# Third PSUM bank for the U/Z projection pairs, with the projection and value schedules re-spread over the moves and end-of-pass scaling moved to the Vector engine

A Trainium2 kernel in raw Bass, reviewed for correctness before it was run.

## The reference

~~~python
import numpy as np
import jax
import jax.numpy as jnp
def _softmax(x, axis=-1):
    return jax.nn.softmax(x, axis=axis)
def _gelu(x):
    return jax.nn.gelu(x, approximate=True)
def _silu(x):
    return jax.nn.silu(x)
def _sigmoid(x):
    return jax.nn.sigmoid(x)
def _layernorm(x, axis=-1, eps=1e-05):
    m = jnp.mean(x, axis=axis, keepdims=True)
    v = jnp.var(x, axis=axis, keepdims=True)
    return (x - m) / jnp.sqrt(v + eps)
def _scatter_add(tgt, idx, src, axis=0):
    return tgt.at[idx].add(src)
def _segment_sum(src, seg, n):
    return jax.ops.segment_sum(src, seg, n)
kernel_name = 'mk_prb_d1_jaxref_r8_68d156'
def setup_inputs(seed: int=0):
    np.random.seed(seed)
    _w = jnp.asarray
    def _L0_attn_setup():
        import jax, jax.numpy as jnp
        import numpy as np
        EPS = 1e-06
        def rms(z):
            return z / jnp.sqrt(jnp.mean(z * z, axis=-1, keepdims=True) + EPS)
        def polar_orthogonal(W, iters=12):
            X = W / (jnp.linalg.norm(W) + 1e-08)
            def body(X, _):
                Xn = 1.5 * X - 0.5 * (X @ X.T @ X)
                return (Xn, None)
            X, _ = jax.lax.scan(body, X, None, length=iters)
            return X
        def _reference_tuple_inner(x, Wq, Wv, Wc, identity, W_lh, W_rh):
            B, T, C = x.shape
            O_lh = polar_orthogonal(W_lh)
            O_rh = polar_orthogonal(W_rh)
            q = jnp.einsum('btc,dc->btd', x, Wq)
            v = jnp.einsum('btc,dc->btd', x, Wv)
            def step(h, q_t):
                h_new = rms(h @ O_lh.T + q_t @ O_rh.T)
                return (h_new, h_new)
            h0 = jnp.broadcast_to(identity, (B, C))
            _, qs = jax.lax.scan(step, h0, jnp.swapaxes(q, 0, 1))
            qs = jnp.swapaxes(qs, 0, 1)
            Y = jnp.einsum('btc,dc->btd', qs * v, Wc)
            return (Y, qs)
        key = jax.random.key(seed)
        ks = jax.random.split(key, 8)
        B, T, C = (4, 512, 128)
        s = 1.0 / np.sqrt(C)
        x = jax.random.normal(ks[0], (B, T, C), dtype=jnp.float32)
        Wq = jax.random.normal(ks[1], (C, C), dtype=jnp.float32) * s
        Wv = jax.random.normal(ks[2], (C, C), dtype=jnp.float32) * s
        Wc = jax.random.normal(ks[3], (C, C), dtype=jnp.float32) * s
        identity = jax.random.uniform(ks[4], (C,), dtype=jnp.float32)
        W_lh = jax.random.normal(ks[5], (C, C), dtype=jnp.float32) * s
        W_rh = jax.random.normal(ks[6], (C, C), dtype=jnp.float32) * s
        return {'x': x, 'Wq': Wq, 'Wv': Wv, 'Wc': Wc, 'identity': identity, 'W_lh': W_lh, 'W_rh': W_rh}
    _L0_attn_in = _L0_attn_setup()
    def _L0_ffn_setup():
        import jax, jax.numpy as jnp
        import numpy as np
        INPUT_SIZE = 128
        OUTPUT_SIZE = 128
        key = jax.random.key(seed)
        kx, kt, kp, ktn, kpn = jax.random.split(key, 5)
        x = jax.random.normal(kx, (8, 256, INPUT_SIZE), dtype=jnp.float32)
        theta = jax.random.normal(kt, (INPUT_SIZE, OUTPUT_SIZE), dtype=jnp.float32) * 0.02
        phi = jax.random.normal(kp, (INPUT_SIZE, OUTPUT_SIZE), dtype=jnp.float32) * 0.02
        theta_noise = jax.random.normal(ktn, (INPUT_SIZE, OUTPUT_SIZE), dtype=jnp.float32) * 0.01
        phi_noise = jax.random.normal(kpn, (INPUT_SIZE, OUTPUT_SIZE), dtype=jnp.float32) * 0.01
        return {'x': x, 'theta': theta, 'phi': phi, 'theta_noise': theta_noise, 'phi_noise': phi_noise}
    _L0_ffn_in = _L0_ffn_setup()
    _d = {'L0_attn_x': _L0_attn_in['x'], 'L0_attn_Wq': _L0_attn_in['Wq'], 'L0_attn_Wv': _L0_attn_in['Wv'], 'L0_attn_Wc': _L0_attn_in['Wc'], 'L0_attn_identity': _L0_attn_in['identity'], 'L0_attn_W_lh': _L0_attn_in['W_lh'], 'L0_attn_W_rh': _L0_attn_in['W_rh'], 'L0_ffn_theta': _L0_ffn_in['theta'], 'L0_ffn_phi': _L0_ffn_in['phi'], 'L0_ffn_theta_noise': _L0_ffn_in['theta_noise'], 'L0_ffn_phi_noise': _L0_ffn_in['phi_noise']}
    _x0 = _d['L0_attn_x']
    _d['L0_attn_x'] = jax.random.normal(jax.random.fold_in(jax.random.key(seed), 1), (8, 512, 128), dtype=_x0.dtype)
    del _x0
    return _d
def reference(L0_attn_x, L0_attn_Wq, L0_attn_Wv, L0_attn_Wc, L0_attn_identity, L0_attn_W_lh, L0_attn_W_rh, L0_ffn_theta, L0_ffn_phi, L0_ffn_theta_noise, L0_ffn_phi_noise):
    def _L0_attn_ref(x, Wq, Wv, Wc, identity, W_lh, W_rh):
        import jax, jax.numpy as jnp
        import numpy as np
        EPS = 1e-06
        def rms(z):
            return z / jnp.sqrt(jnp.mean(z * z, axis=-1, keepdims=True) + EPS)
        def polar_orthogonal(W, iters=12):
            X = W / (jnp.linalg.norm(W) + 1e-08)
            def body(X, _):
                Xn = 1.5 * X - 0.5 * (X @ X.T @ X)
                return (Xn, None)
            X, _ = jax.lax.scan(body, X, None, length=iters)
            return X
        def _reference_tuple_inner(x, Wq, Wv, Wc, identity, W_lh, W_rh):
            B, T, C = x.shape
            O_lh = polar_orthogonal(W_lh)
            O_rh = polar_orthogonal(W_rh)
            q = jnp.einsum('btc,dc->btd', x, Wq)
            v = jnp.einsum('btc,dc->btd', x, Wv)
            def step(h, q_t):
                h_new = rms(h @ O_lh.T + q_t @ O_rh.T)
                return (h_new, h_new)
            h0 = jnp.broadcast_to(identity, (B, C))
            _, qs = jax.lax.scan(step, h0, jnp.swapaxes(q, 0, 1))
            qs = jnp.swapaxes(qs, 0, 1)
            Y = jnp.einsum('btc,dc->btd', qs * v, Wc)
            return (Y, qs)
        return _reference_tuple_inner(x, Wq, Wv, Wc, identity, W_lh, W_rh)[0]
    def _L0_ffn_ref(x, theta, phi, theta_noise, phi_noise):
        import jax, jax.numpy as jnp
        import numpy as np
        INPUT_SIZE = 128
        OUTPUT_SIZE = 128
        real = jnp.einsum('bti,io->bto', x, jnp.cos(theta + theta_noise))
        imag = jnp.einsum('bti,io->bto', x, jnp.sin(phi + phi_noise))
        return jnp.sqrt(real * real + imag * imag)
    x = L0_attn_x
    xn = _layernorm(x, axis=-1)
    x = x + _L0_attn_ref(xn, L0_attn_Wq, L0_attn_Wv, L0_attn_Wc, L0_attn_identity, L0_attn_W_lh, L0_attn_W_rh) + _L0_ffn_ref(xn, L0_ffn_theta, L0_ffn_phi, L0_ffn_theta_noise, L0_ffn_phi_noise)
    return x
_drawn_inputs = setup_inputs
def setup_inputs(seed=0):
    import zlib
    import numpy as np
    out = dict(_drawn_inputs(seed))
    spreads = {}
    factors = {'L0_attn_identity': 4.661, 'L0_ffn_theta': 8.0, 'L0_ffn_theta_noise': 8.0}
    for name, (base, spread) in spreads.items():
        noise = np.random.default_rng([zlib.crc32(name.encode()), seed]).standard_normal(out[name].shape)
        drawn = base * np.exp(spread * noise) if base else spread * noise
        out[name] = jnp.asarray(drawn.astype(out[name].dtype))
    for name, factor in factors.items():
        out[name] = (out[name] * factor).astype(out[name].dtype)
    return out
~~~

## The kernel before

This version passed the check below.

Parts that the change does not touch are left out, as marked.

~~~python
from contextlib import ExitStack
import math
import concourse.bass as bass
from concourse import mybir
ALU = mybir.AluOpType
ACT = mybir.ActivationFunctionType
F32 = mybir.dt.float32
BF16 = mybir.dt.bfloat16
I32 = mybir.dt.int32
LN_EPS = 1e-5
RMS_EPS = 1e-6
NORM_EPS = 1e-8
POLAR_ITERS = 12
STEPS = 32
FIRST = 25
GUESS_PASSES = 2
TOL = 2e-5
TWO_PI_A = 6.28125
TWO_PI_B = 0.0019350051879882812
TWO_PI_C = 2.0 * math.pi - TWO_PI_A - TWO_PI_B
ROUND = 12582912.0
SIN_MAX = 3.1415925
LN_ITER = 1
def bass_layer(nc, x, Wq, Wv, Wc, identity, W_lh, W_rh, theta, phi, theta_noise, phi_noise, out):
    B, T, C = x.shape
    P = C
    NCHUNK = T // STEPS
    BANK = 512
    BT = BANK // P
    BATCHES = STEPS // BT
    STORES = (4, 8, 12, 16, 20, 24, 28, 30, 32)
    assert P == 128 and B * NCHUNK == P and FIRST % 2 == 1
    E = P + 1
    PITCH = P + 2
    EPS_COL = math.sqrt(RMS_EPS * C)
    MOVES = [(j, p) for p in range(GUESS_PASSES + 1) for j in range(0 if p else FIRST + 1, STEPS, 2)]
    LAST = len(MOVES)
    GUESSES = LAST - STEPS // 2
    def step_of(s):
        return MOVES[s - 1][0] + 1 if s else FIRST
    def ends_pass(s):
        return s > 0 and step_of(s) == STEPS - 1
    def bounds_before(s):
        return sum(ends_pass(i) for i in range(s))
    CHECK = bounds_before(LAST)
    FIRST_PAIR = FIRST // 2
    PAIRS = [*range(FIRST_PAIR + 1, STEPS // 2), *range(FIRST_PAIR + 1)]
    def uz(j):
        return (j // 2) * 3 + (2 if j % 2 else 0)
    def pair_width(q):
        return 2 if q == FIRST_PAIR else 3
    PAIRS_A = {0: (1, 2, 3), 1: (5, 6), 2: (8, 9)}
    PAIRS_B = {0: (4,), 1: (7,), 2: (10,), 3: (11,), 4: (12,), 5: (13,), 6: (14,), 7: (15,)}
    FFN_A = {m: m - 3 for m in range(3, 3 + STEPS // 2)}
    V_A = {10: 2, 11: 4, 12: 6, 13: 8, 14: 10}
    V_B = {8: 0, 9: 1, 10: 3, 11: 5, 12: 7, 13: 9, 14: 11, 15: 12, 16: 13, 17: 14, 18: 15}
    assert GUESSES == 19
    ctx = ExitStack()
    with ctx:
        def sb(name, shape, dt=F32):
            return ctx.enter_context(nc.sbuf_tensor(name, shape, dt))
        def sem(name):
            return ctx.enter_context(nc.semaphore(name))
        bank = [ctx.enter_context(nc.psum_tensor(f"bank{i}", [P, BANK], F32)) for i in range(8)]
        X = sb("X", [P, STEPS, C])
        XN = sb("XN", [P, STEPS, C])
        XF = sb("XF", [P, STEPS, C])
        OUT = sb("OUT", [P, STEPS, C])
        XNT = sb("XNT", [P, STEPS * P])
        VT = sb("VT", [P, STEPS * P])
        UZ = sb("UZ", [P, STEPS // 2 * 3, PITCH])
        W = sb("W", [P, PITCH])
        WMID = sb("WMID", [P, PITCH])
        WT = [sb(f"WT{i}", [P, P]) for i in range(2)]
        WTM = [sb(f"WTM{i}", [P, P]) for i in range(2)]
        EDGE = [sb(f"EDGE{i}", [P, B, NCHUNK]) for i in range(2)]
        DIAG = sb("DIAG", [P, P])
        SQE = sb("SQE", [P, PITCH])
        SQM = sb("SQM", [P, PITCH])
        SSE = sb("SSE", [P, 2])
        SSM = sb("SSM", [P, 1])
        RT = sb("RT", [P, STEPS])
        RINV = sb("RINV", [P, STEPS])
        EINV = sb("EINV", [P, 1])
        EINV2 = sb("EINV2", [P, 1])
        REND = sb("REND", [P, 1])
        RSTART = sb("RSTART", [P, 1])
        SHIFTED = sb("SHIFTED", [P, P])
        E0COL = sb("E0COL", [P, 1])
        PV = sb("PV", [P, 4, P])
        DIFF = sb("DIFF", [P, P])
        DIFF2 = sb("DIFF2", [P, P])
        SIZE2 = sb("SIZE2", [P, P])
        MINUS_TOL2 = sb("MINUS_TOL2", [P, 1])
        SAMES = sb("SAMES", [1, P])
        SAME = sb("SAME", [1, 1])
        FLAG = sb("FLAG", [1, 2], I32)
        STATS = sb("STATS", [P, STEPS, 6])
        MV = sb("MV", [P, STEPS, 2])
        SD = sb("SD", [P, STEPS])
        RSTD = sb("RSTD", [P, STEPS])
        SHIFT = sb("SHIFT", [P, STEPS])
        WQ = sb("WQ", [P, P])
        WV = sb("WV", [P, P])
        WC = sb("WC", [P, P])
        WVT = sb("WVT", [P, P])
        WCT = sb("WCT", [P, P])
        MNT = sb("MNT", [P, 2, P])
        M = sb("M", [P, P])
        O2T = sb("O2T", [P, P])
        OL = sb("OL", [P, P])
        WP = [sb(f"WP{m}", [P, P]) for m in range(2)]
        PX = [sb(f"PX{m}", [P, P]) for m in range(2)]
        PXT = [[sb(f"PXT{m}_{par}", [P, P]) for m in range(2)] for par in range(2)]
        PP = [sb(f"PP{m}", [P, P]) for m in range(2)]
        SSW = sb("SSW", [P, 2])
        NRM = sb("NRM", [P, 2])
        NRE = sb("NRE", [P, 2])
        NRI = sb("NRI", [P, 2])
        ROOT_OF_ONE = sb("ROOT_OF_ONE", [P, 2])
        H0 = sb("H0", [P, 1])
        IDENT = sb("IDENT", [P, P])
        IDENT15 = sb("IDENT15", [P, P])
        ONES = sb("ONES", [P, P])
        ONES16 = sb("ONES16", [P, P], BF16)
        EPS_LN = sb("EPS_LN", [P, 1])
        ANG = sb("ANG", [P, 2, P])
        NOISE = sb("NOISE", [P, 2, P])
        TURN = sb("TURN", [P, 2, P])
        CS = sb("CS", [P, 2 * P])
        FSQ = sb("FSQ", [P, 2, 2, 2 * P])
        FS = sb("FS", [P, 2, 2, P])
        FR = sb("FR", [P, 2, 2, P])
# ... lines 134 to 147 left out
        S = {n: sem(n) for n in names}
# ... lines 149 to 157 left out
        OT = PXT[POLAR_ITERS % 2]
        GRAM, NEXT, NEXTT, PRE = bank[0:2], bank[2:4], bank[4:6], bank[6:8]
        YB, PB, TB, FILL = bank[0:4]
        FB, PJ = bank[4:6], bank[6:8]
        OUT_BANKS, TM = bank[4:7], bank[7]
        def split(ap):
            return ap.rearrange("p (b k) -> p b k", b=B)
        def edge_new(buf):
            return buf[:, :, 1:NCHUNK]
        def edge(buf):
            return buf[:, :, :].rearrange("p b k -> p (b k)")
        def ends(ap):
# ... lines 170 to 174 left out
        def stationary(s):
            return edge(EDGE[bounds_before(s) % 2]) if ends_pass(s) else WT[s % 2][:, :]
        def norm_of(s):
            return RSTART[:, 0:1] if ends_pass(s) else RT[:, step_of(s):step_of(s) + 1]
        block = ctx.enter_context(nc.Block())
        @block.sync
        def _(sp):
# ... lines 182 to 187 left out
            for first, last in zip((0, *STORES), STORES):
                sp.wait_ge(S["out_done"], last)
                sp.dma_start(out_view[:, first:last, :], OUT[:, first:last, :]).then_inc(S["stored"], 16)
            sp.wait_ge(S["stored"], 16 * len(STORES))
            sp.wait_ge(S["flag_ready"], 1)
            more = sp.value_load(FLAG[0:1, 0:1], min_val=0, max_val=1)
            with sp.If(more > 0):
                sp.wait_ge(S["redo_out"], (NCHUNK - 1) * STEPS)
                sp.dma_start(out_view, OUT[:, :, :]).then_inc(S["stored"], 16)
                sp.wait_ge(S["stored"], 16 * (len(STORES) + 1))
            sp.end_ifs()
        def further_passes(eng, starts, one_step):
# ... lines 200 to 210 left out
        def _(pool):
            pool.memset(IDENT[:, :], 0.0).then_inc(S["ident_ready"], 1)
            pool.wait_ge(S["ident_ready"], 1)
            pool.affine_select(out=IDENT[:, :], in_=IDENT[:, :], compare_op=ALU.not_equal, fill=1.0, base=0,
                               pattern=[[-1, P]], channel_multiplier=1).then_inc(S["ident_ready"], 1)
            for src, dst in ((theta, ANG[:, 0, :]), (phi, ANG[:, 1, :]),
                             (theta_noise, NOISE[:, 0, :]), (phi_noise, NOISE[:, 1, :])):
                pool.dma_start(dst, src).then_inc(S["ang_loaded"], 16)
            pool.dma_start(H0[:, :], identity.rearrange("(c a) -> c a", a=1)).then_inc(S["h0_loaded"], 16)
            for b in range(BATCHES):
                pool.wait_ge(S["rstd_done"], b + 1)
                for t in (b * BT, b * BT + 3):
                    pool.tensor_scalar(XN[:, t, :], X[:, t, :], MV[:, t, 0:1], RSTD[:, t:t + 1],
                                       ALU.subtract, ALU.mult).then_inc(S["xn_pool"], 1)
            def end_scaled(e):
                pool.wait_ge(einv_ready, e + 1)
                pool.tensor_scalar(DIAG[:, :], IDENT[:, :], EINV[:, 0:1], None, ALU.mult).then_inc(diag_ready, 1)
            def ffn_sum(f):
                pool.wait_ge(S["ffn_sq"], f + 1)
                if f >= 2:
                    pool.wait_ge(S["ffn_root"], f - 1)
                pool.tensor_tensor(FS[:, f % 2, :, :], FSQ[:, f % 2, :, 0:P], FSQ[:, f % 2, :, P:2 * P],
                                   ALU.add).then_inc(S["ffn_sum"], 1)
            def ffn_added(f):
                pool.wait_ge(S["ffn_root"], f + 1)
                pool.tensor_tensor(XF[:, 2 * f:2 * f + 2, :], X[:, 2 * f:2 * f + 2, :], FR[:, f % 2, :, :],
                                   ALU.add).then_inc(S["xf_done"], 1)
            end_scaled(0)
            for f in range(STEPS // 2):
                if f == FFN_A[GUESSES - 1]:
                    end_scaled(1)
                ffn_sum(f)
                if f:
                    ffn_added(f - 1)
            ffn_added(STEPS // 2 - 1)
            pool.wait_ge(wt_ready, GUESSES + 1)
            pool.tensor_tensor(SIZE2[:, :], edge(EDGE[(CHECK + 1) % 2]), edge(EDGE[(CHECK + 1) % 2]),
                               ALU.mult).then_inc(S["size2_done"], 1)
            pool.wait_ge(S["v_copied"], BATCHES)
            for j in range(STEPS):
                m = GUESSES + j // 2
                if j % 2:
                    pool.wait_ge(wt_ready, m + 2)
                    wt = WT[(m + 1) % 2]
                else:
                    pool.wait_ge(wtm_ready, j // 2 + 1)
                    wt = WTM[m % 2]
                if j >= 4:
                    pool.wait_ge(S["y_done"], j - 3)
                pool.tensor_tensor(PV[:, j % 4, :], VT[:, tile(j)], wt[:, :], ALU.mult).then_inc(S["pv_done"], 1)
            def again(p, j):
                pool.wait_ge(S["redo_wt"], redone(p, j) + 1)
                pool.tensor_tensor(PV[:, 0, :], VT[:, tile(j)], WT[0][:, :], ALU.mult).then_inc(S["redo_pv"], 1)
            further_passes(pool, lambda: None, again)
        @block.scalar
        def _(act):
            act.dma_start(WP[1][:, :], W_rh).then_inc(S["wp_loaded"], 16)
            act.wait_ge(S["ones_ready"], 1)
            act.activation(ROOT_OF_ONE[:, 0:1], ONES[:, 0:1], ACT.Sqrt)
            act.wait_ge(S["polar_tot"], 1)
            act.activation(NRM[:, :], PRE[0][:, 0:2], ACT.Sqrt).then_inc(S["polar_nrm"], 1)
            def rows_normalised(b, k):
                if 0 <= b < BATCHES:
# ... lines 274 to 308 left out
            act.copy(M[:, :], GRAM[1][:, 0:P]).then_inc(S["m_copied"], 1)
            act.wait_ge(S["o2_done"], 1)
            act.copy(O2T[:, :], NEXT[1][:, 0:P]).then_inc(S["o2_copied"], 1)
            xt_copied(BATCHES - 1)
            def root_of_state(s):
                act.wait_ge(ss_ready, s + 1)
                if not ends_pass(s) or s == LAST:
                    j = step_of(s)
                    act.activation(RT[:, j:j + 1], SSE[:, s % 2:s % 2 + 1], ACT.Sqrt,
                                   scale=1.0 / C).then_inc(r_ready, 1)
                    return
                e = bounds_before(s)
                act.wait_ge(einv_ready, e + 1)
                act.activation(REND[:, :], SSE[:, s % 2:s % 2 + 1], ACT.Sqrt,
                               scale=EINV2[:, 0:1]).then_inc(rend_ready, 1)
                act.wait_ge(S["e0_placed"], 1)
                act.wait_ge(shifted, e + 1)
                act.activation(RSTART[:, :], FILL[:, P:P + 1], ACT.Identity,
                               bias=E0COL[:, 0:1]).then_inc(r_ready, 1)
            def norm_of_state(s):
                if s == 0:
                    act.wait_ge(S["u_first_copied"], 1)
                else:
                    act.wait_ge(w_ready, s)
                act.activation(SQE[:, 0:E], state(s)[:, 0:E], ACT.Square,
                               accum_out=SSE[:, s % 2:s % 2 + 1]).then_inc(ss_ready, 1)
                root_of_state(s)
            def pair_copied(i):
                q = PAIRS[i]
                n = pair_width(q)
                act.wait_ge(S["uz_done"], i + 1)
                act.copy(UZ[:, uz(2 * q):uz(2 * q) + n, 0:P],
                         PJ[i % 2][:, 0:n * P].rearrange("p (a c) -> p a c", a=n)).then_inc(S["uz_copied"], 1)
            def v_copied(b):
                act.wait_ge(S["v_done"], 2 * b + 2)
                act.copy(VT[:, b * BANK:(b + 1) * BANK], PJ[b % 2][:, :]).then_inc(S["v_copied"], 1)
            def ffn_squared(f):
                act.wait_ge(S["ffn_done"], f + 1)
                if f >= 2:
                    act.wait_ge(S["ffn_sum"], f - 1)
                act.activation(FSQ[:, f % 2, :, :], FB[f % 2][:, :].rearrange("p (a c) -> p a c", a=2),
                               ACT.Square).then_inc(S["ffn_sq"], 1)
            def ffn_root(f):
                act.wait_ge(S["ffn_sum"], f + 1)
                if f >= 2:
# ... lines 354 to 357 left out
            for m in range(LAST):
                j = MOVES[m][0]
                if m < GUESSES:
                    act.wait_ge(ssm_ready, m + 1)
                else:
                    act.wait_ge(mid_ready, m + 1)
                    act.activation(SQM[:, 0:E], WMID[:, 0:E], ACT.Square, accum_out=SSM[:, 0:1]).then_inc(ssm_ready, 1)
                    act.wait_ge(ssm_ready, m + 1)
                act.activation(RT[:, j:j + 1], SSM[:, 0:1], ACT.Sqrt, scale=1.0 / C).then_inc(rm_ready, 1)
                norm_of_state(m + 1)
                for i in (*PAIRS_A.get(m, ()), *PAIRS_B.get(m, ())):
                    pair_copied(i)
                if m in FFN_A:
                    ffn_squared(FFN_A[m])
                if m - 1 in FFN_A:
                    ffn_root(FFN_A[m - 1])
                for i in (V_A.get(m, 0), V_B.get(m, 0)):
                    if i % 2:
                        v_copied(i // 2)
            def again(p, j):
                act.wait_ge(S["redo_w"], redone(p, j) + 1)
                act.activation(SQE[:, 0:E], W[:, 0:E], ACT.Square, accum_out=SSE[:, 0:1]).then_inc(S["redo_ss"], 1)
                act.wait_ge(S["redo_ss"], redone(p, j) + 1)
                act.activation(RT[:, j:j + 1], SSE[:, 0:1], ACT.Sqrt, scale=1.0 / C).then_inc(S["redo_r"], 1)
            further_passes(act, lambda: None, again)
        @block.vector
        def _(dve):
# ... lines 385 to 388 left out
            for b in (YB, PB):
                dve.memset(b[:, P:E], 0.0).then_inc(S["eps_ready"], 1)
            dve.memset(UZ[:, :, P:E], EPS_COL).then_inc(S["eps_ready"], 1)
            for i in range(2):
                dve.memset(EDGE[i][:, :, 0:1], 0.0).then_inc(S["edge_init"], 1)
            dve.wait_ge(S["ident_ready"], 2)
            dve.tensor_scalar(IDENT15[:, :], IDENT[:, :], 1.5, None, ALU.mult).then_inc(S["id15_ready"], 1)
            dve.wait_ge(S["wp_loaded"], 2 * 16)
            for m in range(2):
# ... lines 398 to 400 left out
            dve.wait_ge(S["polar_nrm"], 1)
            dve.tensor_scalar(NRE[:, :], NRM[:, :], NORM_EPS, None, ALU.add).then_inc(S["polar_nre"], 1)
            dve.wait_ge(S["polar_nre"], 1)
            dve.reciprocal(NRI[:, :], NRE[:, :]).then_inc(S["polar_inv"], 1)
            dve.wait_ge(S["polar_inv"], 1)
            dve.wait_ge(S["wp_transposed"], 1)
            for m in range(2):
                dve.tensor_scalar(PX[m][:, :], WP[m][:, :], NRI[:, m:m + 1], None,
                                  ALU.mult).then_inc(S["px_copied"], 1)
            for m in range(2):
                dve.tensor_scalar(PXT[0][m][:, :], PRE[1][:, m * P:(m + 1) * P], NRI[:, m:m + 1], None,
                                  ALU.mult).then_inc(pxt_copied[m], 1)
            def angles_sum():
                dve.wait_ge(S["ang_loaded"], 4 * 16)
                dve.tensor_tensor(ANG[:, :, :], ANG[:, :, :], NOISE[:, :, :], ALU.add).then_inc(S["ang_sum"], 1)
            def angles_shifted():
                dve.wait_ge(S["ang_sum"], 1)
                dve.tensor_scalar(ANG[:, 0, :], ANG[:, 0, :], math.pi / 2, None, ALU.add).then_inc(S["ang_sum"], 1)
            def turns():
                dve.wait_ge(S["ang_sum"], 2)
                dve.tensor_scalar(TURN[:, :, :], ANG[:, :, :], 0.5 / math.pi, ROUND, ALU.mult,
                                  ALU.add).then_inc(S["turn_a"], 1)
            def turns_rounded():
                dve.wait_ge(S["turn_a"], 1)
                dve.tensor_scalar(TURN[:, :, :], TURN[:, :, :], ROUND, None, ALU.subtract).then_inc(S["turn_b"], 1)
            def turns_off(n, part):
                dve.wait_ge(S["turn_b"], 1)
                if n:
                    dve.wait_ge(S["turn_c"], n)
                dve.scalar_tensor_tensor(out=ANG[:, :, :], in0=TURN[:, :, :], scalar=-part, in1=ANG[:, :, :],
                                         op0=ALU.mult, op1=ALU.add).then_inc(S["turn_c"], 1)
            def angles_clipped():
                dve.wait_ge(S["turn_c"], 3)
# ... lines 434 to 441 left out
            def place_shift():
                dve.memset(SHIFTED[:, :], 0.0).then_inc(S["shift_placed"], 1)
                dve.wait_ge(S["shift_placed"], 1)
                dve.tensor_copy(split(SHIFTED[:, :])[:, :, 1:NCHUNK],
                                ends(IDENT[:, :])).then_inc(S["shift_placed"], 1)
            def place_e0():
                dve.tensor_reduce(E0COL[:, :], split(IDENT[:, :])[:, :, 0], mybir.AxisListType.X,
# ... lines 449 to 468 left out
            def rows_normalised(b):
                if 0 <= b < BATCHES:
                    dve.wait_ge(S["rstd_done"], b + 1)
                    t = b * BT + 1
                    dve.scalar_tensor_tensor(out=SHIFT[:, t:t + 2], in0=MV[:, t:t + 2, 0], scalar=-1.0,
                                             in1=RSTD[:, t:t + 2], op0=ALU.mult,
                                             op1=ALU.mult).then_inc(S["shift_done"], 1)
            dve.wait_ge(S["id15_ready"], 1)
            for it in range(POLAR_ITERS):
                for m in range(2):
                    dve.wait_ge(S["gram_done"], it * 2 + m + 1)
                    dve.scalar_tensor_tensor(out=PP[m][:, :], in0=GRAM[m][:, 0:P], scalar=-0.5,
                                             in1=IDENT15[:, :], op0=ALU.mult, op1=ALU.add).then_inc(S["pp_done"], 1)
                    if it and m == 0 or it == POLAR_ITERS - 1:
                        dve.wait_ge(S["px_transposed"], it * 2 - 1 + m)
# ... lines 484 to 516 left out
            dve.wait_ge(S["nt_done"], 1)
            dve.tensor_copy(MNT[:, 1, :], GRAM[1][:, 0:P]).then_inc(S["nt_copied"], 1)
            def transposed(s):
                dve.wait_ge(t_done, s + 1)
                if ends_pass(s):
                    dve.wait_ge(S["h0_placed"], 2)
                    dve.tensor_copy(edge_new(EDGE[bounds_before(s) % 2]), ends(TB[:, 0:P])).then_inc(wt_ready, 1)
                else:
                    if s >= GUESSES + 3:
                        dve.wait_ge(S["pv_done"], step_of(s) - 3)
                    dve.tensor_copy(WT[s % 2][:, :], TB[:, 0:P]).then_inc(wt_ready, 1)
            def end_prepared(s):
                j = step_of(s)
                dve.wait_ge(r_ready, s + 1)
                dve.reciprocal(EINV[:, :], RT[:, j:j + 1])
                dve.reciprocal(EINV2[:, :], SSE[:, s % 2:s % 2 + 1]).then_inc(einv_ready, 1)
            def mid(m, j):
                dve.wait_ge(S["eps_ready"], 3)
                dve.wait_ge(S["uz_copied"], min(m, len(PAIRS) - 1) + 1)
                dve.wait_ge(r_ready, m + 1)
                dve.wait_ge(y1_done, m + 1)
                dve.scalar_tensor_tensor(out=WMID[:, 0:E], in0=UZ[:, uz(j), 0:E], scalar=norm_of(m),
                                         in1=YB[:, 0:E], op0=ALU.mult, op1=ALU.add).then_inc(mid_ready, 1)
            def mid_norm(m):
                dve.wait_ge(mid_ready, m + 1)
                dve.tensor_tensor_reduce(out=SQM[:, 0:E], in0=WMID[:, 0:E], in1=WMID[:, 0:E], scale=1.0,
                                         scalar=0.0, op0=ALU.mult, op1=ALU.add,
                                         accum_out=SSM[:, 0:1]).then_inc(ssm_ready, 1)
            def second(m, j):
                dve.wait_ge(y2_done, m + 1)
                dve.scalar_tensor_tensor(out=PB[:, 0:P], in0=UZ[:, uz(j) + 1, 0:P], scalar=norm_of(m),
                                         in1=PB[:, 0:P], op0=ALU.mult, op1=ALU.add).then_inc(pre_ready, 1)
            def end(m, j):
                dve.wait_ge(pre_ready, m + 1)
                dve.wait_ge(rm_ready, m + 1)
                dve.scalar_tensor_tensor(out=W[:, 0:E], in0=UZ[:, uz(j + 1), 0:E], scalar=RT[:, j:j + 1],
                                         in1=PB[:, 0:E], op0=ALU.mult, op1=ALU.add).then_inc(w_ready, 1)
            def mid_transposed(m, j):
                dve.wait_ge(tm_done, j // 2 + 1)
# ... lines 556 to 558 left out
            def inverses(m, j):
                dve.wait_ge(rm_ready, m + 1)
                dve.wait_ge(r_ready, m + 2)
                dve.reciprocal(RINV[:, j:j + 2], RT[:, j:j + 2]).then_inc(S["rinv_done"], 1)
            def written(j):
                dve.wait_ge(S["xf_done"], j // 2 + 1)
                dve.wait_ge(S["rinv_done"], j // 2 + 1)
                dve.wait_ge(S["y_done"], j + 1)
                dve.scalar_tensor_tensor(out=OUT[:, j, :], in0=OUT_BANKS[j % 3][:, 0:P], scalar=RINV[:, j:j + 1],
                                         in1=XF[:, j, :], op0=ALU.mult, op1=ALU.add).then_inc(S["out_done"], 1)
            transposed(0)
            for m in range(GUESSES):
                j = MOVES[m][0]
                mid(m, j)
                mid_norm(m)
                second(m, j)
                if ends_pass(m + 1):
                    end_prepared(m)
                end(m, j)
                transposed(m + 1)
            for m in range(GUESSES, LAST):
                j = MOVES[m][0]
                mid(m, j)
                second(m, j)
                mid_transposed(m, j)
                end(m, j)
                if j:
                    written(j - 1)
                if m + 1 < LAST:
                    transposed(m + 1)
                else:
                    dve.wait_ge(t_done, LAST + 1)
                    dve.wait_ge(S["pv_done"], STEPS - 4)
                    dve.tensor_copy(WT[LAST % 2][:, :], TB[:, 0:P]).then_inc(wt_ready, 1)
                    dve.wait_ge(S["rinv_done"], STEPS // 2 - 1)
                    dve.tensor_scalar(DIAG[:, :], IDENT[:, :], RINV[:, STEPS - 3:STEPS - 2], None,
                                      ALU.mult).then_inc(diag_ready, 1)
                inverses(m, j)
                written(j)
            written(STEPS - 1)
            dve.wait_ge(t_done, LAST + 2)
            dve.tensor_copy(edge_new(EDGE[CHECK % 2]), ends(TB[:, 0:P])).then_inc(S["edges"], 1)
            dve.wait_ge(S["edges"], 1)
            dve.tensor_tensor(DIFF[:, :], edge(EDGE[CHECK % 2]), edge(EDGE[(CHECK + 1) % 2]),
                              ALU.subtract).then_inc(S["diff_done"], 1)
            dve.wait_ge(S["diff_done"], 1)
            dve.tensor_tensor(DIFF2[:, :], DIFF[:, :], DIFF[:, :], ALU.mult).then_inc(S["diff2_done"], 1)
            dve.wait_ge(S["same_tot"], 1)
            dve.tensor_scalar(SAMES[:, :], YB[0:1, 0:P], 0.0, None, ALU.is_le, ALU.add,
                              accum_out=SAME[:, :]).then_inc(S["same_row"], 1)
            dve.wait_ge(S["same_row"], 1)
            dve.tensor_scalar(FLAG[:, 0:1], SAME[:, :], P - 0.5, None, ALU.is_lt).then_inc(S["flag_ready"], 1)
            dve.wait_ge(S["stored"], 16 * len(STORES))
            def end_normalised(n):
                j = STEPS - 1
                dve.tensor_scalar(DIAG[:, :], IDENT[:, :], RINV[:, j:j + 1], None, ALU.mult).then_inc(S["redo_diag"], 1)
                dve.wait_ge(S["redo_end"], n)
                dve.tensor_copy(edge_new(EDGE[CHECK % 2]), ends(TB[:, 0:P])).then_inc(S["edges"], 1)
            def starts():
                dve.wait_ge(S["rinv_done"], STEPS // 2)
                end_normalised(1)
            def again(p, j):
                dve.wait_ge(S["redo_y"], redone(p, j) + 1)
                dve.scalar_tensor_tensor(out=W[:, 0:E], in0=UZ[:, uz(j), 0:E],
                                         scalar=RT[:, j - 1:j] if j else ONES[:, 0:1],
                                         in1=YB[:, 0:E], op0=ALU.mult, op1=ALU.add).then_inc(S["redo_w"], 1)
                dve.wait_ge(S["redo_t"], redone(p, j) + 1)
                dve.tensor_copy(WT[0][:, :], TB[:, 0:P]).then_inc(S["redo_wt"], 1)
                dve.wait_ge(S["redo_r"], redone(p, j) + 1)
                dve.reciprocal(RINV[:, j:j + 1], RT[:, j:j + 1]).then_inc(S["redo_rinv"], 1)
                dve.wait_ge(S["redo_yo"], redone(p, j) + 1)
                dve.wait_ge(S["redo_rinv"], redone(p, j) + 1)
                dve.scalar_tensor_tensor(out=OUT[:, j, :], in0=OUT_BANKS[0][:, 0:P], scalar=RINV[:, j:j + 1],
                                         in1=XF[:, j, :], op0=ALU.mult, op1=ALU.add).then_inc(S["redo_out"], 1)
                if j == STEPS - 1:
                    end_normalised(p + 1)
            further_passes(dve, starts, again)
        @block.tensor
        def _(pe):
            def keep_warm(n):
                for _ in range(n):
                    pe.matmul(bank[4][:, 0:P], ONES[:, :], ONES[:, :], start=True, stop=True)
            def fill(n):
                for _ in range(n):
                    pe.matmul(FILL[:, 0:P], ONES16[:, :], ONES16[:, :], start=True, stop=True)
# ... lines 644 to 665 left out
            for it in range(POLAR_ITERS):
# ... lines 667 to 670 left out
                if it:
                    for m in range(2):
                        pe.transpose(NEXTT[m][:, 0:P], PX[m][:, :], IDENT[:, :]).then_inc(S["px_transposed"], 1)
                if it == 1:
                    pe.wait_ge(S["w_loaded"], 3 * 16)
                    for i, w in enumerate((WV, WC)):
                        last = pe.transpose(PRE[1][:, (2 + i) * P:(3 + i) * P], w[:, :], IDENT[:, :])
                    last.then_inc(S["w_transposed"], 1)
                if it < POLAR_ITERS - 1:
# ... lines 680 to 705 left out
            def transposed(s):
                if s == 0:
                    pe.wait_ge(S["u_first_copied"], 1)
                    pe.wait_ge(S["o2_copied"], 1)
                else:
                    pe.wait_ge(w_ready, s)
                if ends_pass(s) and s < LAST:
                    e = bounds_before(s)
                    pe.wait_ge(diag_ready, e + 1)
                    pe.matmul(TB[:, 0:P], W[:, 0:P], DIAG[:, :], start=True, stop=True).then_inc(t_done, 1)
                    pe.wait_ge(S["shift_placed"], 2)
                    pe.wait_ge(rend_ready, e + 1)
                    pe.matmul(FILL[:, P:P + 1], SHIFTED[:, :], REND[:, :], start=True, stop=True).then_inc(shifted, 1)
                else:
                    pe.transpose(TB[:, 0:P], state(s)[:, 0:P], IDENT[:, :]).then_inc(t_done, 1)
            def pair(i):
                q = PAIRS[i]
                if i < 2:
                    pe.wait_ge(S["xt_copied"], BATCHES - 1 + i)
                else:
                    pe.wait_ge(S["uz_copied"], i - 1)
                pe.wait_ge(S["nt_copied"], 1)
                b = PJ[i % 2]
                last = pe.matmul(b[:, 0:2 * P], XNT[:, tile(2 * q)], MNT[:, :, :].rearrange("p a c -> p (a c)"),
                                 start=True, stop=True)
                if q != FIRST_PAIR:
                    last = pe.matmul(b[:, 2 * P:3 * P], XNT[:, tile(2 * q + 1)], MNT[:, 0, :], start=True, stop=True)
                last.then_inc(S["uz_done"], 1)
            def ffn(f):
                if f == 0:
                    pe.wait_ge(S["cs_done"], 1)
                if f >= 2:
                    pe.wait_ge(S["ffn_sq"], f - 1)
                for i in range(2):
                    last = pe.matmul(FB[f % 2][:, i * 2 * P:(i + 1) * 2 * P], XNT[:, tile(2 * f + i)], CS[:, :],
                                     start=True, stop=True)
                last.then_inc(S["ffn_done"], 1)
            def values(i):
                b, half = divmod(i, 2)
                if i == 0:
                    pe.wait_ge(S["uz_copied"], len(PAIRS))
                if half == 0 and b >= 2:
                    pe.wait_ge(S["v_copied"], b - 1)
                pe.matmul(PJ[b % 2][:, half * 2 * P:(half + 1) * 2 * P], WVT[:, :],
                          XNT[:, b * BANK + half * 2 * P:b * BANK + (half + 1) * 2 * P],
                          start=True, stop=True).then_inc(S["v_done"], 1)
# ... lines 752 to 762 left out
            for m in range(LAST):
                j = MOVES[m][0]
                pe.wait_ge(wt_ready, m + 1)
                pe.matmul(YB[:, 0:P], stationary(m), OT[0][:, :], start=True, stop=True).then_inc(y1_done, 1)
                pe.matmul(PB[:, 0:P], stationary(m), O2T[:, :], start=True, stop=True).then_inc(y2_done, 1)
                for i in PAIRS_A.get(m, ()):
                    pair(i)
                if m in FFN_A:
                    ffn(FFN_A[m])
                if m in V_A:
                    values(V_A[m])
                if m >= GUESSES:
                    if j:
                        projected(j - 1)
                        fill(3)
                    else:
                        pe.wait_ge(S["v_copied"], BATCHES)
                    pe.wait_ge(mid_ready, m + 1)
                    pe.transpose(TM[:, 0:P], WMID[:, 0:P], IDENT[:, :]).then_inc(tm_done, 1)
                    fill(3)
                transposed(m + 1)
                for i in PAIRS_B.get(m, ()):
                    pair(i)
                if m in V_B:
                    values(V_B[m])
                if m >= GUESSES:
                    projected(j)
                    fill(4)
            projected(STEPS - 1)
            pe.wait_ge(wt_ready, LAST + 1)
            pe.wait_ge(diag_ready, CHECK + 1)
            pe.matmul(TB[:, 0:P], W[:, 0:P], DIAG[:, :], start=True, stop=True).then_inc(t_done, 1)
            pe.wait_ge(S["size2_done"], 1)
            pe.wait_ge(S["tol_ready"], 1)
            pe.matmul(YB[0:1, 0:P], MINUS_TOL2[:, :], SIZE2[:, :], start=True, stop=False)
            pe.wait_ge(S["diff2_done"], 1)
            pe.matmul(YB[0:1, 0:P], ONES[:, 0:1], DIFF2[:, :], start=False, stop=True).then_inc(S["same_tot"], 1)
            def end_normalised(n):
                pe.wait_ge(S["redo_diag"], n)
                pe.matmul(TB[:, 0:P], W[:, 0:P], DIAG[:, :], start=True, stop=True).then_inc(S["redo_end"], 1)
            def again(p, j):
                if j == 0:
                    pe.wait_ge(S["edges"], p + 1)
                else:
                    pe.wait_ge(S["redo_out"], redone(p, j))
                pe.matmul(YB[:, 0:P], WT[0][:, :] if j else edge(EDGE[CHECK % 2]), OT[0][:, :],
                          start=True, stop=True).then_inc(S["redo_y"], 1)
                pe.wait_ge(S["redo_w"], redone(p, j) + 1)
                pe.transpose(TB[:, 0:P], W[:, 0:P], IDENT[:, :]).then_inc(S["redo_t"], 1)
                pe.wait_ge(S["redo_pv"], redone(p, j) + 1)
                pe.matmul(OUT_BANKS[0][:, 0:P], PV[:, 0, :], WCT[:, :], start=True, stop=True).then_inc(S["redo_yo"], 1)
# ... lines 814 to 816 left out
_INS = ['L0_attn_x', 'L0_attn_Wq', 'L0_attn_Wv', 'L0_attn_Wc', 'L0_attn_identity', 'L0_attn_W_lh', 'L0_attn_W_rh',
        'L0_ffn_theta', 'L0_ffn_phi', 'L0_ffn_theta_noise', 'L0_ffn_phi_noise']
_OUTS = [((8, 512, 128), 'float32')]
def kernel(**inputs):
# ... lines 821 to 826 left out
    for name in _INS:
        a = _np.ascontiguousarray(inputs[name])
        arrays[f"in_{name}_dram"] = a
        args.append(nc.dram_tensor(f"in_{name}_dram", a.shape, _mybir.dt.from_np(a.dtype), kind="ExternalInput").ap())
    for i, (shape, dtype) in enumerate(_OUTS):
        dt = _mybir.dt.from_np(_np.dtype(dtype))
        args.append(nc.dram_tensor(f"out_{i}_dram", shape, dt, kind="ExternalOutput").ap())
# ... lines 834 to 837 left out
~~~

## The change

The change shortens the critical path of the recurrence. The U/Z projection pairs now rotate over three PSUM banks, borrowing bank 5 until the feed-forward products need it, so the TensorE waits less for the ScalarE to empty a bank. The pair and value matmuls are re-spread over the moves. The end-of-pass scaling (`EINV`, `DIAG`) is done wholly on the VectorE before the move's first product, GpSimd's late feed-forward and check work is tucked behind the first `PV` products, and the filler matmuls are rebalanced.

~~~diff
--- before.py
+++ after.py
@@ -48,13 +48,14 @@
     def uz(j):
         return (j // 2) * 3 + (2 if j % 2 else 0)
     def pair_width(q):
         return 2 if q == FIRST_PAIR else 3
-    PAIRS_A = {0: (1, 2, 3), 1: (5, 6), 2: (8, 9)}
-    PAIRS_B = {0: (4,), 1: (7,), 2: (10,), 3: (11,), 4: (12,), 5: (13,), 6: (14,), 7: (15,)}
+    PAIRS_A = {0: (1, 2), 1: (4, 5), 2: (7, 8)}
+    PAIRS_B = {0: (3,), 1: (6,), 2: (9,), 3: (10,), 4: (11,), 5: (12,), 6: (13,), 7: (14,), 8: (15,)}
+    PAIR_BANK = [6, 7, 5, 6, 7, 5, 6, 7, 5, 6, 7, 6, 7, 6, 7, 6]
     FFN_A = {m: m - 3 for m in range(3, 3 + STEPS // 2)}
-    V_A = {10: 2, 11: 4, 12: 6, 13: 8, 14: 10}
-    V_B = {8: 0, 9: 1, 10: 3, 11: 5, 12: 7, 13: 9, 14: 11, 15: 12, 16: 13, 17: 14, 18: 15}
+    V_A = {10: 2, 11: 4, 12: 6, 13: 8, 14: 10, 15: 12}
+    V_B = {9: 0, 10: 1, 11: 3, 12: 5, 13: 7, 14: 9, 15: 11, 16: 13, 17: 14, 18: 15}
     assert GUESSES == 19
     ctx = ExitStack()
     with ctx:
         def sb(name, shape, dt=F32):
@@ -221,11 +222,8 @@
                 pool.wait_ge(S["rstd_done"], b + 1)
                 for t in (b * BT, b * BT + 3):
                     pool.tensor_scalar(XN[:, t, :], X[:, t, :], MV[:, t, 0:1], RSTD[:, t:t + 1],
                                        ALU.subtract, ALU.mult).then_inc(S["xn_pool"], 1)
-            def end_scaled(e):
-                pool.wait_ge(einv_ready, e + 1)
-                pool.tensor_scalar(DIAG[:, :], IDENT[:, :], EINV[:, 0:1], None, ALU.mult).then_inc(diag_ready, 1)
             def ffn_sum(f):
                 pool.wait_ge(S["ffn_sq"], f + 1)
                 if f >= 2:
                     pool.wait_ge(S["ffn_root"], f - 1)
@@ -234,19 +232,12 @@
             def ffn_added(f):
                 pool.wait_ge(S["ffn_root"], f + 1)
                 pool.tensor_tensor(XF[:, 2 * f:2 * f + 2, :], X[:, 2 * f:2 * f + 2, :], FR[:, f % 2, :, :],
                                    ALU.add).then_inc(S["xf_done"], 1)
-            end_scaled(0)
             for f in range(STEPS // 2):
-                if f == FFN_A[GUESSES - 1]:
-                    end_scaled(1)
                 ffn_sum(f)
                 if f:
                     ffn_added(f - 1)
-            ffn_added(STEPS // 2 - 1)
-            pool.wait_ge(wt_ready, GUESSES + 1)
-            pool.tensor_tensor(SIZE2[:, :], edge(EDGE[(CHECK + 1) % 2]), edge(EDGE[(CHECK + 1) % 2]),
-                               ALU.mult).then_inc(S["size2_done"], 1)
             pool.wait_ge(S["v_copied"], BATCHES)
             for j in range(STEPS):
                 m = GUESSES + j // 2
                 if j % 2:
@@ -257,8 +248,13 @@
                     wt = WTM[m % 2]
                 if j >= 4:
                     pool.wait_ge(S["y_done"], j - 3)
                 pool.tensor_tensor(PV[:, j % 4, :], VT[:, tile(j)], wt[:, :], ALU.mult).then_inc(S["pv_done"], 1)
+                if j == 1:
+                    ffn_added(STEPS // 2 - 1)
+                if j == 3:
+                    pool.tensor_tensor(SIZE2[:, :], edge(EDGE[(CHECK + 1) % 2]), edge(EDGE[(CHECK + 1) % 2]),
+                                       ALU.mult).then_inc(S["size2_done"], 1)
             def again(p, j):
                 pool.wait_ge(S["redo_wt"], redone(p, j) + 1)
                 pool.tensor_tensor(PV[:, 0, :], VT[:, tile(j)], WT[0][:, :], ALU.mult).then_inc(S["redo_pv"], 1)
             further_passes(pool, lambda: None, again)
@@ -317,9 +313,9 @@
                     act.activation(RT[:, j:j + 1], SSE[:, s % 2:s % 2 + 1], ACT.Sqrt,
                                    scale=1.0 / C).then_inc(r_ready, 1)
                     return
                 e = bounds_before(s)
-                act.wait_ge(einv_ready, e + 1)
+                act.wait_ge(einv_ready, 2 * e + 2)
                 act.activation(REND[:, :], SSE[:, s % 2:s % 2 + 1], ACT.Sqrt,
                                scale=EINV2[:, 0:1]).then_inc(rend_ready, 1)
                 act.wait_ge(S["e0_placed"], 1)
                 act.wait_ge(shifted, e + 1)
@@ -337,9 +333,9 @@
                 q = PAIRS[i]
                 n = pair_width(q)
                 act.wait_ge(S["uz_done"], i + 1)
                 act.copy(UZ[:, uz(2 * q):uz(2 * q) + n, 0:P],
-                         PJ[i % 2][:, 0:n * P].rearrange("p (a c) -> p a c", a=n)).then_inc(S["uz_copied"], 1)
+                         bank[PAIR_BANK[i]][:, 0:n * P].rearrange("p (a c) -> p a c", a=n)).then_inc(S["uz_copied"], 1)
             def v_copied(b):
                 act.wait_ge(S["v_done"], 2 * b + 2)
                 act.copy(VT[:, b * BANK:(b + 1) * BANK], PJ[b % 2][:, :]).then_inc(S["v_copied"], 1)
             def ffn_squared(f):
@@ -525,15 +521,19 @@
                     if s >= GUESSES + 3:
                         dve.wait_ge(S["pv_done"], step_of(s) - 3)
                     dve.tensor_copy(WT[s % 2][:, :], TB[:, 0:P]).then_inc(wt_ready, 1)
             def end_prepared(s):
-                j = step_of(s)
+                j, e = step_of(s), bounds_before(s)
                 dve.wait_ge(r_ready, s + 1)
-                dve.reciprocal(EINV[:, :], RT[:, j:j + 1])
+                dve.reciprocal(EINV[:, :], RT[:, j:j + 1]).then_inc(einv_ready, 1)
                 dve.reciprocal(EINV2[:, :], SSE[:, s % 2:s % 2 + 1]).then_inc(einv_ready, 1)
+                dve.wait_ge(einv_ready, 2 * e + 1)
+                dve.tensor_scalar(DIAG[:, :], IDENT[:, :], EINV[:, 0:1], None, ALU.mult).then_inc(diag_ready, 1)
             def mid(m, j):
-                dve.wait_ge(S["eps_ready"], 3)
-                dve.wait_ge(S["uz_copied"], min(m, len(PAIRS) - 1) + 1)
+                if m == 0:
+                    dve.wait_ge(S["eps_ready"], 3)
+                if m < len(PAIRS):
+                    dve.wait_ge(S["uz_copied"], m + 1)
                 dve.wait_ge(r_ready, m + 1)
                 dve.wait_ge(y1_done, m + 1)
                 dve.scalar_tensor_tensor(out=WMID[:, 0:E], in0=UZ[:, uz(j), 0:E], scalar=norm_of(m),
                                          in1=YB[:, 0:E], op0=ALU.mult, op1=ALU.add).then_inc(mid_ready, 1)
@@ -568,13 +568,13 @@
                                          in1=XF[:, j, :], op0=ALU.mult, op1=ALU.add).then_inc(S["out_done"], 1)
             transposed(0)
             for m in range(GUESSES):
                 j = MOVES[m][0]
+                if ends_pass(m + 1):
+                    end_prepared(m)
                 mid(m, j)
                 mid_norm(m)
                 second(m, j)
-                if ends_pass(m + 1):
-                    end_prepared(m)
                 end(m, j)
                 transposed(m + 1)
             for m in range(GUESSES, LAST):
                 j = MOVES[m][0]
@@ -721,20 +721,23 @@
             def pair(i):
                 q = PAIRS[i]
                 if i < 2:
                     pe.wait_ge(S["xt_copied"], BATCHES - 1 + i)
-                else:
-                    pe.wait_ge(S["uz_copied"], i - 1)
-                pe.wait_ge(S["nt_copied"], 1)
-                b = PJ[i % 2]
+                if PAIR_BANK[i] in PAIR_BANK[:i]:
+                    pe.wait_ge(S["uz_copied"], max(k for k in range(i) if PAIR_BANK[k] == PAIR_BANK[i]) + 1)
+                if i == 0:
+                    pe.wait_ge(S["nt_copied"], 1)
+                b = bank[PAIR_BANK[i]]
                 last = pe.matmul(b[:, 0:2 * P], XNT[:, tile(2 * q)], MNT[:, :, :].rearrange("p a c -> p (a c)"),
                                  start=True, stop=True)
                 if q != FIRST_PAIR:
                     last = pe.matmul(b[:, 2 * P:3 * P], XNT[:, tile(2 * q + 1)], MNT[:, 0, :], start=True, stop=True)
                 last.then_inc(S["uz_done"], 1)
             def ffn(f):
                 if f == 0:
                     pe.wait_ge(S["cs_done"], 1)
+                if f == 1:
+                    pe.wait_ge(S["uz_copied"], max(k for k in range(len(PAIRS)) if PAIR_BANK[k] == 5) + 1)
                 if f >= 2:
                     pe.wait_ge(S["ffn_sq"], f - 1)
                 for i in range(2):
                     last = pe.matmul(FB[f % 2][:, i * 2 * P:(i + 1) * 2 * P], XNT[:, tile(2 * f + i)], CS[:, :],
@@ -773,22 +776,22 @@
                     values(V_A[m])
                 if m >= GUESSES:
                     if j:
                         projected(j - 1)
-                        fill(3)
+                        fill(2)
                     else:
                         pe.wait_ge(S["v_copied"], BATCHES)
                     pe.wait_ge(mid_ready, m + 1)
                     pe.transpose(TM[:, 0:P], WMID[:, 0:P], IDENT[:, :]).then_inc(tm_done, 1)
-                    fill(3)
+                    fill(6)
                 transposed(m + 1)
                 for i in PAIRS_B.get(m, ()):
                     pair(i)
                 if m in V_B:
                     values(V_B[m])
                 if m >= GUESSES:
                     projected(j)
-                    fill(4)
+                    fill(2)
             projected(STEPS - 1)
             pe.wait_ge(wt_ready, LAST + 1)
             pe.wait_ge(diag_ready, CHECK + 1)
             pe.matmul(TB[:, 0:P], W[:, 0:P], DIAG[:, :], start=True, stop=True).then_inc(t_done, 1)
~~~

## The check

The check is the build for the chip, then a run in the instruction-level simulator with its race detector on. The run must end, and the outputs must be finite and agree with the reference within bounds. The ways it can end:

A. it passes
B. a data race: two accesses to the same memory (SBUF, PSUM or DRAM) that nothing orders, a PSUM bank conflict among them
C. a semaphore race: a wait that different increments can meet, or an increment or clear that is not ordered with a wait and can change what the wait sees
D. deadlock or hang: instructions wait on each other for ever, whether the build finds the cycle, the simulator stops, or the run times out
E. NaN or inf turns up in an output or on the way
F. wrong values: finite, but they differ from the reference by more than the check allows
G. a read of memory that was never written or still holds another tile's data, or an access out of bounds
H. the build refuses the kernel: no space, an operand or instruction that the hardware rules do not allow, or a check of the builder such as low-precision accumulation
I. the chip stops the program with an error

## The review, before the run

Constants: `LAST` is 35, `GUESSES` is 19, and passes end at states 3, 19 and 35. There are 16 pairs and 16 value half-batches.

**Value schedule (least trust).** `values(i)` writes half `i % 2` of batch `i // 2` into `PJ[b % 2]` and increments `v_done`. `v_copied(b)` waits only for a count, `act.wait_ge(S["v_done"], 2 * b + 2)`, and then reads all 512 columns of the bank. The count proves batch `b` complete only if both its halves are among the first `2 * b + 2` issued.

- In a move, TensorE issues `V_A` before `transposed(m + 1)` and `V_B` after it.
- The old order was 0, 1, 2, 3 and so on.
- The new tables give m=9: 0; m=10: 2 then 1; m=11: 4 then 3; and so on to m=15: 12 then 11. Moves 16, 17 and 18 then issue 13, 14 and 15.

ScalarE calls `v_copied(0)` at m=10, because `V_B[10]` is 1. Its wait for 2 is met by `values(0)` and `values(2)`. `values(1)` makes the count 3 and writes `PJ[0][:, 256:512]`, bank 6, which the copy reads.

Other orderings at m=10 do not help. `norm_of_state(11)` waits for `w_ready`, which comes from VectorE work before `values(1)`. `ffn_squared(7)` waits for `ffn(7)`, issued before `values(2)`. `ffn_root(6)` waits only on GpSimd. `values(1)` itself waits for nothing.

ScalarE may well arrive later in practice, since it has several activations first, but no semaphore says so. The same hole recurs for `v_copied(1)` to `v_copied(5)`: at m=15 the wait for 12 is met without `values(11)`. Batches 6 and 7 are sound.

The Trainium skill's PSUM page says that two engines on one bank and quadrant collide rather than being arbitrated. For `v_copied(0)`, reading early would give stale pair or transpose columns. Those bytes were written before, so this is not an uninitialised read.

**Pair banks.** Reuse waits come from `PAIR_BANK`: pair 3 needs `uz_copied` 1, pair 8 needs 6, pair 11 needs 10, pair 15 needs 14. Each copy is issued by ScalarE in an earlier move or before the loop, so there is no cycle. PE and ScalarE both take pairs in order 0 to 15, so `uz_done` counts are sound. `values(0)` waits for all 16 copies before reusing banks 6 and 7.

**Bank 5.** `ffn(1)` waits for `uz_copied` 9, which covers pair 8. Its earlier user, `NEXTT[1]`, feeds `PXT`, which TensorE must have waited for in the polar stage. That code is partly hidden but very likely closed.

**mid.** The dropped waits are redundant: m=15 already waits for 16 copies, and `eps_ready` is waited at m=0.

**End of pass.** `einv_ready` rises twice per end, both times from VectorE in order. `2 * e + 1` covers `EINV` before the same-engine scalar read. ScalarE's `2 * e + 2` covers `EINV2`. `diag_ready` reaches 1, 2 and 3 as TensorE expects. `DIAG` reuse is ordered by `t_done`, and `EINV2` reuse by `r_ready`. Moving `end_prepared` ahead of `mid` adds no cycle.

**GpSimd.** `ffn_added(15)` waits for `ffn_root` 16, issued by ScalarE at m=19 without needing `PV`. `written(30)` still finds `xf_done` 16. `SIZE2` runs after `wt_ready` 22, past the `EDGE[1]` write at 20, and `EDGE[1]` is not rewritten.

**Fillers.** They write only `FILL[:, 0:P]`. The `RSTART` read of that bank precedes them through `r_ready`, `mid` and `mid_ready`.

**Shapes and numerics.** No arithmetic or layout changes.

Chances: A 6%, B 85%, C 2%, D 2%, E 1%, F 3%, G 1%, H 0%, I 0%.

Forecast: B

## The result

The version failed with a data race.

~~~text
PsumBankConflict: PSUM bank conflict (core 0): Activation READ(bank6) and the earlier PE WRITE(bank6) both use PSUM bank 6, partitions 0-31, and nothing orders them: the earlier instruction is PE instruction #206 and engine Activation is only synchronized with PE instructions through #204. Two engines may not access one 2048-byte PSUM bank within the same 32-partition quadrant at the same time, reads included and whether or not their bytes overlap (here partitions 0-127 on PE and 0-127 on Activation): the bank is one single-ported RAM per partition and the hardware does not arbitrate. On trn2 the NEFF runs to completion and NRT reports TRAINIUM_NC_ERROR_TYPE_PSUM_COLLISION (NRT_EXEC_COMPLETED_WITH_ERR, code 1004), a colliding read can return corrupted data and a colliding Activation or DVE write is mostly dropped; measured for every pairing of a PE write, an Activation read or write and a DVE read or write in one block, clean across quadrants and across banks. Order the two with a semaphore wait, or put them on different banks. (neuron-cc's scheduler fences such pairs, in a pass concourse does not run; Tile serializes the accesses to each PSUM bank.)
Prior Instruction I-2915 :  PE Matmult out=[dt.float32@bank6_set+256:[[512, 128], [1, 256]]] in=[dt.float32@XNT_set+256:[[4096, 128], [1, 256]], dt.float32@WVT_set:[[128, 128], [1, 128]]] start_tensor_calc=True stop_tensor_calc=True tile_size=(128, 128) tile_position=(0, 0)  update:S[v_done]++1
Current Instruction I-749 : ACT TensorCopy wait:S[v_done]>=2 out=[dt.float32@VT_set:[[4096, 128], [1, 512]]] in=[dt.float32@bank6_set:[[512, 128], [1, 512]]]  update:S[v_copied]++1
  Fil
~~~

## The repair

A later version passed the same check. Against the failing version:

~~~diff
--- before.py
+++ after.py
@@ -47,20 +47,20 @@
     PAIRS = [*range(FIRST_PAIR + 1, STEPS // 2), *range(FIRST_PAIR + 1)]
     def uz(j):
         return (j // 2) * 3 + (2 if j % 2 else 0)
     def pair_width(q):
         return 2 if q == FIRST_PAIR else 3
     PAIRS_A = {0: (1, 2), 1: (4, 5), 2: (7, 8)}
     PAIRS_B = {0: (3,), 1: (6,), 2: (9,), 3: (10,), 4: (11,), 5: (12,), 6: (13,), 7: (14,), 8: (15,)}
     PAIR_BANK = [6, 7, 5, 6, 7, 5, 6, 7, 5, 6, 7, 6, 7, 6, 7, 6]
     FFN_A = {m: m - 3 for m in range(3, 3 + STEPS // 2)}
-    V_A = {10: 2, 11: 4, 12: 6, 13: 8, 14: 10, 15: 12}
-    V_B = {9: 0, 10: 1, 11: 3, 12: 5, 13: 7, 14: 9, 15: 11, 16: 13, 17: 14, 18: 15}
+    V_A = {m: 2 * m - 19 for m in range(10, 16)}
+    V_B = {9: 0, **{m: 2 * m - 18 for m in range(10, 16)}, 16: 13, 17: 14, 18: 15}
     assert GUESSES == 19
     ctx = ExitStack()
     with ctx:
         def sb(name, shape, dt=F32):
             return ctx.enter_context(nc.sbuf_tensor(name, shape, dt))
         def sem(name):
             return ctx.enter_context(nc.semaphore(name))
         bank = [ctx.enter_context(nc.psum_tensor(f"bank{i}", [P, BANK], F32)) for i in range(8)]
         X = sb("X", [P, STEPS, C])
~~~

## Why

The fault is the order in which the new tables make TensorE issue the value matmuls. `values(i)` writes half `i % 2` of batch `i // 2` into `PJ[b % 2]` and increments `v_done`. ScalarE's `v_copied(b)` then reads the whole bank after a bare count, `act.wait_ge(S["v_done"], 2 * b + 2)`. That count proves both halves present only if both halves of batch `b` are among the first `2 * b + 2` issued, as they are in the order 0, 1, 2, 3 and so on.

Within a move, TensorE runs `values(V_A[m])` before `transposed(m + 1)` and `values(V_B[m])` after it. The old tables gave 0 at move 8, 1 at move 9, then 2 and 3 at move 10, and so on, all in index order. The change started `V_B` one move later, at move 9, but left the `V_A` entries 10 to 14 as they were. Half 1 therefore slipped to `V_B` of move 10, behind half 2 in `V_A` of the same move.

The new issue order is 0; 2, 1; 4, 3; 6, 5; 8, 7; 10, 9; 12, 11; 13; 14; 15.

The count at move 10 runs as follows.
1. `values(0)` has made `v_done` 1 at move 9.
2. `values(2)` makes it 2.
3. ScalarE reaches `v_copied(0)` in move 10, because `V_B[10]` is odd, and its wait for 2 is satisfied.
4. The transpose into `TB` and then `values(1)` follow on TensorE, and no wait of ScalarE up to that copy covers `values(1)`.

The message agrees in every operand. The PE write goes to `bank6_set+256` from `XNT_set+256` with `WVT_set`, which is `values(1)`. The read has `wait:S[v_done]>=2` and writes `VT_set` from offset 0, which is `v_copied(0)`. Instruction #206 against synchronisation through #204 fits `values(2)`, the transpose and `values(1)` as consecutive instructions.

No other path orders the pair. `norm_of_state(11)` waits for `w_ready`, and `end(10)` on VectorE needs nothing that TensorE does after `values(2)`. By the same count, the waits of `v_copied(1)` to `v_copied(5)` are also met one half too early. Batches 6 and 7 are sound.

The repair changes only the two tables. `V_A = {m: 2 * m - 19 for m in range(10, 16)}` gives 1, 3, 5, 7, 9, 11. `V_B` gives 0 at move 9, then 2, 4, 6, 8, 10, 12, then 13, 14, 15. The issue order is 0; 1, 2; 3, 4; up to 11, 12; 13; 14; 15. The unchanged wait for `2 * b + 2` now implies both halves of batch `b`.

ScalarE still makes each copy in the same move, since its loop only looks for odd entries in either table. `values(4)` still waits for the first copy before it reuses bank 6. This is a cure: the condition that the wait relies on is true again.

The three-bank rotation, the double increment of `einv_ready`, the earlier `end_prepared`, the GpSimd reordering and the filler counts have nothing to do with the fault. The repair leaves them as they were, and that version passes.

The evidence does not settle whether the copied values were wrong in the failing run. The tool calls the PE write the earlier access, so the copy may have read finished data. The same fault in batches 1 to 5 is derived from the code, not shown by a run.

## On a chip

It could do harm on a chip. The tool message and the Trainium skill's PSUM page say that a TensorE write meeting a ScalarE read in one bank and quadrant is not arbitrated, ends with status 1004 and can corrupt the read, and a copy that ran early would also take stale columns. Whether the two would in fact overlap on silicon rests on timing that nothing shown measures.

## The review in hindsight

The review named the cause and the letter. The deciding step was to write out the issue order from the new tables and set it against the count: "Its wait for 2 is met by `values(0)` and `values(2)`." It then closed the alternative orderings through `norm_of_state(11)`, `ffn_squared(7)` and `ffn_root(6)`, and did not accept likely timing as an ordering.

One side remark was not fully established. "Those bytes were written before, so this is not an uninitialised read" holds for columns 256 to 383 of bank 6, which a three-wide pair wrote. For columns 384 to 511 of that bank, no earlier write appears in the code printed. The remark bore only on the choice between B and G.

## What to carry to other kernels

A wait on a cumulative count identifies particular producers only while those producers are issued in the order that the count assumes. When a change edits a schedule table, list the producer's new issue order slot by slot and check, for each consumer wait, which instruction brings the semaphore to its threshold. Where two tables feed one stream, shifting one of them can swap neighbours without touching any wait. In PSUM this matters even when the read usually comes later, because unordered accesses by two engines to one bank and quadrant can meet there, and the check reports them as a conflict.
